# A change to a kernel

A Trainium2 kernel in raw Bass. Each change is traced through the code before it is run; then its result is given, and at the end why.

## The inputs

From the reference program:

~~~python
kernel_name = 'mk_xattn_ffn_d4_seqx_r4_9b000d'
~~~

The reference program's inputs, by name, type and shape:

~~~text
x: float32 [4, 512, 256]
ctx_1024: float32 [4, 512, 256]
fside_BxSxS2_0: float32 [4, 512, 512]
mask_1x1xSxS2_ik0: int32 [1, 1, 512, 512]
mask_1x1xSxS2_ic1: int32 [1, 1, 512, 512]
L0_xattn_wq: float32 [256, 256]
L0_xattn_bq: float32 [256]
L0_xattn_wk: float32 [256, 256]
L0_xattn_bk: float32 [256]
L0_xattn_wv: float32 [256, 256]
L0_xattn_bv: float32 [256]
L0_xattn_wo: float32 [256, 256]
L0_xattn_bo: float32 [256]
L0_ffn_gate_w: float32 [16, 256]
L0_ffn_w1: float32 [16, 256, 1024]
L0_ffn_w2: float32 [16, 1024, 256]
L1_xattn_w_q: float32 [256, 1024]
L1_xattn_b_q: float32 [1024]
L1_xattn_w_k: float32 [256, 1024]
L1_xattn_b_k: float32 [1024]
L1_xattn_w_v: float32 [256, 1024]
L1_xattn_b_v: float32 [1024]
L1_xattn_w_o: float32 [1024, 256]
L1_xattn_b_o: float32 [256]
L1_xattn_ln_g: float32 [256]
L1_xattn_ln_b: float32 [256]
L1_ffn_gate_w: float32 [32, 256]
L1_ffn_gate_b: float32 [32]
L1_ffn_w1: float32 [32, 257, 1024]
L1_ffn_w2: float32 [32, 1025, 256]
L2_xattn_Wq: float32 [256, 256]
L2_xattn_Wkv: float32 [512, 256]
L2_xattn_Wo: float32 [256, 256]
L2_ffn_gate_w: float32 [256, 8]
L2_ffn_bias: float32 [8]
L2_ffn_up_w: float32 [8, 256, 1024]
L2_ffn_up_b: float32 [8, 1024]
L2_ffn_down_w: float32 [8, 1024, 256]
L2_ffn_down_b: float32 [8, 256]
L2_ffn_sw_up: float32 [256, 1024]
L2_ffn_sb_up: float32 [1024]
L2_ffn_sw_down: float32 [1024, 256]
L2_ffn_sb_down: float32 [256]
L3_xattn_Wk: float32 [256, 256]
L3_xattn_bk: float32 [256]
L3_xattn_Wv: float32 [256, 256]
L3_xattn_bv: float32 [256]
L3_xattn_Wo: float32 [256, 256]
L3_xattn_bo: float32 [256]
L3_xattn_gammas: float32 [16, 1, 1]
L3_ffn_U1: float32 [256, 64]
L3_ffn_V1: float32 [64, 1024]
L3_ffn_b1: float32 [1024]
L3_ffn_U2: float32 [1024, 64]
L3_ffn_V2: float32 [64, 256]
L3_ffn_b2: float32 [256]
~~~

## The kernel

This version passes the check below. Parts that the changes do not touch are left out, as marked.

~~~python
from contextlib import ExitStack
import numpy as np
import concourse.bass as bass
from concourse import mybir
F32 = mybir.dt.float32
BF16 = mybir.dt.bfloat16
I32 = mybir.dt.int32
U32 = mybir.dt.uint32
ALU = mybir.AluOpType
ACT = mybir.ActivationFunctionType
AX = mybir.AxisListType
ds = bass.ds
P = 128
B, S, D = 4, 512, 256
# ... lines 15 to 18 left out
H = 16
# ... lines 20 to 274 left out
def attention(c, tag, dk, qs, ks, vaug, o_dram, mask=None):
# ... lines 276 to 289 left out
    with ExitStack() as ctx:
# ... lines 291 to 320 left out
        with nc.Block() as block:
# ... lines 322 to 353 left out
            def _(pe):
# ... lines 355 to 393 left out
                def weigh(u, i):
                    pe.wait_ge(v_ready, u + 1)
                    wait_pos(pe, o_read, u)
                    for kt in range(TB):
                        if kt % 2 == 0:
                            pe.wait_ge(p_done, u * 2 + (kt // 2 + 1))
                        last = nc.tensor.matmul(op[0:VW, :], vst[:, i % 2, kt, :], pT[:, i % 2, kt, :],
                                                start=(kt == 0), stop=(kt == TB - 1))
                    last.then_inc(oT_done, 1)
                def turn_o(u, i):
                    pe.wait_ge(oT_copied, u + 1)
                    for t in range(TB):
                        last = nc.tensor.transpose(op[:, t * OW:(t + 1) * OW], oT[:, i % 2, t * P:(t + 1) * P],
                                                   c.ident[0:OW, 0:OW])
                    last.then_inc(o_done, 1)
                def body(u, i):
# ... lines 410 to 412 left out
                    if not first:
                        weigh(u + (-1), (i + 7) % 8)
# ... lines 415 to 417 left out
                    if not first:
                        turn_o(u + (-1), (i + 7) % 8)
# ... lines 420 to 423 left out
                weigh(U - 1, 7)
                turn_o(U - 1, 7)
# ... lines 426 to 440 left out
            def _(dve):
# ... lines 442 to 460 left out
                def normalise(u, i):
                    dve.wait_ge(o_done, u + 1)
                    o3 = op[:, 0:TB * OW].rearrange("p (t d) -> p t d", d=OW)[:, :, 0:VW]
                    if mask is not None:
                        dve.wait_ge(amv_done, u + 1)
                        nc.vector.tensor_tensor(amo[:, i % 2, :, :], o3, amv[:, i % 2, :, :], ALU.add
                                                ).then_inc(amo_done, 1)
                        dve.wait_ge(amo_done, u + 1)
                        o3 = amo[:, i % 2, :, :]
                    nc.vector.reciprocal(rden[:, i % 2, :], o3[:, :, dk]).then_inc(rden_done, 1)
                    dve.wait_ge(rden_done, u + 1)
                    if isinstance(u, int):
                        if u % H == 0 and u >= 2 * H:
                            dve.wait_ge(o_stored[(u // H) % 2], 16 * (u // H // 2))
                        to = osb[:, (u // H) % 2 * TB:(u // H) % 2 * TB + TB, (u % H) * dk:(u % H) * dk + dk]
                    else:
                        to = osb[:, ds((u // H) % 2 * TB, TB), ds((u % H) * dk, dk)]
                    nc.vector.tensor_tensor(to, o3[:, :, 0:dk],
                                            rden[:, i % 2, :].unsqueeze(2).to_broadcast([P, TB, dk]), ALU.mult
                                            ).then_inc(o_read, 1)
                def body(u, i):
# ... lines 482 to 484 left out
                    if not (isinstance(u, int) and u < 1):
                        normalise(u + (-1), (i + 7) % 8)
# ... lines 487 to 489 left out
                normalise(U - 1, 7)
            @block.scalar
            def _(act):
# ... lines 493 to 498 left out
                def body(u, i):
                    if not (isinstance(u, int) and u + 1 >= U):
                        rows(u + 1, (i + 1) % 8)
                    for j in range(2):
# ... lines 503 to 507 left out
                        if j == 0 and not (isinstance(u, int) and u < 1):
                            turned_copy(u + (-1), (i + 7) % 8)
                def turned_copy(u, i):
                    act.wait_ge(oT_done, u + 1)
                    wait_pos(act, o_done, u + (-1))
                    nc.scalar.copy(oT[0:VW, i % 2, :], op[0:VW, :]).then_inc(oT_copied, 1)
# ... lines 514 to 516 left out
                turned_copy(U - 1, 7)
# ... lines 518 to 736 left out
def pipelined_by(eng, total, m, body):
    rounds = (total - 4) // m
    for u in range(2):
        body(u, u % m)
    with eng.Fori(0, rounds) as r:
        for i in range(2, m + 2):
            body(r * m + i, i % m)
    for u in range(2 + rounds * m, total):
# ... lines 745 to 1032 left out
def expert_choice(c):
# ... lines 1034 to 1036 left out
    with ExitStack() as ctx:
# ... lines 1038 to 1104 left out
        with ExitStack() as ectx:
# ... lines 1106 to 1115 left out
            M = 6
            with nc.Block() as block:
                @block.sync
                def _(sp):
# ... lines 1120 to 1128 left out
                    pipelined_by(sp, E, M, body)
                @block.tensor
                def _(pe):
# ... lines 1132 to 1156 left out
                    def body(u, i):
                        up(u, i)
                        if not isinstance(u, int) or u > 0:
                            down(u + (-1), (i + M - 1) % M)
                    pipelined_by(pe, E, M, body)
                    down(E - 1, (E - 1) % M)
                @block.scalar
                def _(act):
# ... lines 1165 to 1168 left out
                    pipelined_by(act, E, M, body)
                @block.vector
                def _(dve):
# ... lines 1172 to 1176 left out
                    pipelined_by(dve, E, M, body)
# ... lines 1178 to 1545 left out
            def _(act):
                for b in range(B):
                    act.wait_ge(loaded[b], 16)
                    w = apart[:, b * TB:(b + 1) * TB, :]
                    nc.scalar.activation(w, w, ACT.Sigmoid).then_inc(sig_done, 1)
                for b in range(B):
                    act.wait_ge(sig_done, b + 1)
                    w = apart[:, b * TB:(b + 1) * TB, :]
                    nc.scalar.activation(w, w, ACT.Exp, scale=2.0).then_inc(exp_done, 1)
                act.wait_ge(e_asked, 1)
                nc.scalar.activation(e[:], low[:], ACT.Exp).then_inc(e_done, 1)
                act.wait_ge(l_asked, 1)
                nc.scalar.activation(low[:], e[:], ACT.Ln).then_inc(l_done, 1)
            @block.vector
            def _(dve):
                link = linker(dve, chain)
                dve.wait_ge(cl, 32)
                link(nc.vector.tensor_scalar(neg[:], gam[:], -1.0, None, ALU.mult))
                nc.vector.tensor_scalar(pos[:], gam[:], 0.0, None, ALU.max)
                nc.vector.tensor_tensor(low[:], gam[:], neg[:], ALU.min).then_inc(e_asked, 1)
                for b in range(B):
                    dve.wait_ge(exp_done, b + 1)
                    w = apart[:, b * TB:(b + 1) * TB, :]
                    nc.vector.tensor_tensor(w, w, distance[:], ALU.mult)
                dve.wait_ge(e_done, 1)
                nc.vector.tensor_scalar(e[:], e[:], 1.0, None, ALU.add).then_inc(l_asked, 1)
                dve.wait_ge(l_done, 1)
                link(nc.vector.tensor_tensor(pos[:], pos[:], low[:], ALU.add))
                nc.vector.tensor_tensor(g2[:], pos[:], pos[:], ALU.mult)
def distance_attention(c, tag, qs, ks, vaug, o_dram, mask, apart, g2):
    nc = c.nc
    dk = 16
    HD = H * dk
    VW = dk + 1
    OW = 65
    NP = B * H * TB // 2
    RING = 8
    M = 6
    QPART, KPART = [0, 0, 1, 1, 0, 2], [0, 1, 0, 1, 2, 0]
    ROWS = 6 * dk
    mq, am, vsum, row_mask = mask
    with ExitStack() as ctx:
        qst = c.sb(ctx, tag + "q_stack", [P, RING * S], BF16)
        kst = c.sb(ctx, tag + "k_stack", [P, RING * S], BF16)
        nm1 = c.sb(ctx, tag + "nm1", [P, M, 2], F32)
        nm1c = c.sb(ctx, tag + "nm1c", [P, M, 2], F32)
        ls, lc, rl, sc, mx2, nm2 = (c.sb(ctx, tag + n, [P, M, 2], F32) for n in ("l", "lc", "rl", "sc", "mx2",
                                                                                    "nm2"))
        ex = c.sb(ctx, tag + "first_exp", [P, 2, 2, S + 1], F32)
        fz = c.sb(ctx, tag + "fade", [P, M, 2, S], F32)
        zeros = c.sb(ctx, tag + "zeros", [P, S], F32)
        tiny = c.sb(ctx, tag + "tiny", [P, 1], F32)
        gate = c.sb(ctx, tag + "gate", [P, 1], F32)
        pT = c.sb(ctx, tag + "probs_T", [P, 2, TB, 2 * P], F32)
        vst = c.sb(ctx, tag + "v_unit", [P, 2, TB, VW], F32)
        amv = c.sb(ctx, tag + "amv", [P, 2, 2, VW], F32)
        amo = c.sb(ctx, tag + "amo", [P, 2, 2, VW], F32)
        rden = c.sb(ctx, tag + "rden", [P, 2, 2], F32)
        rdm = c.sb(ctx, tag + "rdm", [P, 2, 2], F32)
        oT = c.sb(ctx, tag + "oT", [OW, 2, 2 * P], F32)
        osb = c.sb(ctx, tag + "o_batch", [P, 2 * TB, HD], F32)
        sps = c.ps(ctx, tag + "scores", [P, 3, 2, 512], F32)
        tp = c.ps(ctx, tag + "probs_tp", [P, TB, P], F32)
        op = c.ps(ctx, tag + "o_acc", [P, 512], F32)
        names = ("group_ready s_done m_done nm_done e_done lc_done rl_done sc_done f_done y_done ln_done z_done "
                 "eff_done clip_done sf_done nm2_done p_done t_done t_copied oT_done oT_copied o_done o_read "
                 "v_ready amv_done amo_done rd_done rdm_done cleared").split()
        sm = {n: c.sem(tag + n) for n in names}
        group_loaded = [c.sem(f"{tag}group_loaded{i}") for i in range(2)]
        o_stored = [c.sem(f"{tag}o_stored{i}") for i in range(2)]
        (group_ready, s_done, m_done, nm_done, e_done, lc_done, rl_done, sc_done, f_done, y_done, ln_done, z_done,
         eff_done, clip_done, sf_done, nm2_done, p_done, t_done, t_copied, oT_done, oT_copied, o_done, o_read,
         v_ready, amv_done, amo_done, rd_done, rdm_done, cleared) = (sm[n] for n in names)
        vflat = vaug[:].rearrange("p t h d -> p (t h d)")
        q3 = qst[:].rearrange("p (h t) -> p h t", t=S)
        k3 = kst[:].rearrange("p (h t) -> p h t", t=S)
        def steps(eng, body):
            rounds = (NP - 2 - M) // M
            for p in range(M):
                body(p, p)
# ... lines 1626 to 1632 stand in the diff
        with nc.Block() as block:
            @block.sync
            def _(sp):
                def load_group(b, hg, wait):
                    half = hg % 2
                    if wait:
                        sp.wait_ge(s_done, wait)
                    for r in range(6):
                        for st, parts, src in ((q3, QPART, qs), (k3, KPART, ks)):
                            sp.dma_start(st[r * dk:(r + 1) * dk, 4 * half:4 * half + 4, :],
                                         src[parts[r], 4 * hg * dk:4 * (hg + 1) * dk, b * S:(b + 1) * S].rearrange(
                                             "(h r) t -> r h t", r=dk)).then_inc(group_loaded[half], 16)
                for g in range(4 * B):
                    load_group(g // 4, g % 4, 8 * (g - 1) if g >= 2 else 0)
                    if g >= 1:
                        sp.wait_ge(group_loaded[(g - 1) % 2], 12 * 16 * ((g - 1) // 2 + 1))
                        sp.sem_inc(group_ready, 1)
                    if g >= 4 and g % 4 == 1:
                        b = g // 4 - 1
                        sp.wait_ge(o_read, 2 * H * (b + 1))
                        sp.dma_start(o_dram[b * S:(b + 1) * S, :].rearrange("(t p) d -> p t d", p=P),
                                     osb[:, (b % 2) * TB:(b % 2 + 1) * TB, :]).then_inc(o_stored[b % 2], 16)
                sp.wait_ge(group_loaded[1], 12 * 16 * 2 * B)
                sp.sem_inc(group_ready, 1)
                sp.wait_ge(o_read, 2 * H * B)
                sp.dma_start(o_dram[(B - 1) * S:B * S, :].rearrange("(t p) d -> p t d", p=P),
                             osb[:, TB:2 * TB, :]).then_inc(o_stored[1], 16)
                for i in range(2):
                    sp.wait_ge(o_stored[i], 16 * B // 2)
            @block.tensor
            def _(pe):
                def scores(p, i):
                    pe.wait_ge(group_ready, p // 8 + 1)
                    wait_pos(pe, sf_done, p * 2 + (-4))
                    slot = (p // 2) % RING
                    for n in range(2):
                        t = 2 * (i % 2) + n
                        nc.tensor.matmul(sps[:, i % 3, n, :], qst[0:ROWS, ds(slot * S + t * P, P)],
                                         kst[0:ROWS, ds(slot * S, S)], start=True, stop=False)
                        last = nc.tensor.matmul(sps[:, i % 3, n, :], c.identb[:], mq[:, t, :], start=False, stop=True)
                    last.then_inc(s_done, 1)
                def turn_probs(p, i, n):
                    pe.wait_ge(p_done, p * 2 + (n + 1))
                    wait_pos(pe, t_copied, p * 2 + n)
                    for kt in range(TB):
                        last = nc.tensor.transpose(tp[:, kt, :], fz[:, i, n, kt * P:(kt + 1) * P], c.ident[:])
                    last.then_inc(t_done, 1)
                def weigh(p, i):
                    pe.wait_ge(v_ready, p + 1)
                    pe.wait_ge(t_copied, p * 2 + 2)
                    wait_pos(pe, o_read, p)
                    for kt in range(TB):
                        last = nc.tensor.matmul(op[0:VW, 0:2 * P], vst[:, i % 2, kt, :], pT[:, i % 2, kt, :],
                                                start=(kt == 0), stop=(kt == TB - 1))
                    last.then_inc(oT_done, 1)
                def turn_o(p, i):
                    pe.wait_ge(oT_copied, p + 1)
                    for n in range(2):
                        last = nc.tensor.transpose(op[:, n * OW:(n + 1) * OW], oT[:, i % 2, n * P:(n + 1) * P],
                                                   c.ident[0:OW, 0:OW])
                    last.then_inc(o_done, 1)
                def body(p, i):
                    j = (i - 2) % M
# ... lines 1696 to 1707 stand in the diff
            @block.gpsimd
            def _(pool):
                def distance(p, i):
                    pool.wait_ge(f_done, p * 2 + 2)
                    w = apart[:, ds((p // (2 * H)) * TB + 2 * (i % 2), 2), :]
                    nc.gpsimd.tensor_tensor(fz[:, i, :, :], fz[:, i, :, :], w, ALU.mult).then_inc(y_done, 1)
                def values(p, i):
                    wait_pos(pool, oT_done, p + (-1))
                    b, h = p // (2 * H), (p // 2) % H
                    nc.gpsimd.tensor_copy(vst[:, i % 2, :, :],
                                          vaug[:, ds(b * TB, TB), ds(h, 1), :].rearrange("p t o d -> p t (o d)")
                                          ).then_inc(v_ready, 1)
                    wait_pos(pool, amo_done, p + (-1))
                    vs = vsum[:, ds(b * (H * VW) + h * VW, VW)].unsqueeze(1).to_broadcast([P, 2, VW])
                    t = 2 * (i % 2)
# ... lines 1723 to 1732 stand in the diff
            def _(act):
                def first_exp(p, i):
                    act.wait_ge(nm_done, p + 1)
                    wait_pos(act, f_done, p * 2 + (-2))
                    for n in range(2):
                        nc.scalar.activation(ex[:, i % 2, n, 1:S + 1], sps[:, i % 3, n, :], ACT.Exp,
                                             bias=nm1c[:, i, n:n + 1], accum_out=ls[:, i, n:n + 1]).then_inc(e_done, 1)
                def fade(p, i):
                    act.wait_ge(y_done, p + 1)
                    act.wait_ge(sc_done, p + 1)
                    for n in range(2):
                        nc.scalar.activation(fz[:, i, n, :], fz[:, i, n, :], ACT.Ln, bias=tiny[:],
                                             scale=sc[:, i, n:n + 1]).then_inc(ln_done, 1)
                    act.wait_ge(ln_done, p * 2 + 2)
                    nc.scalar.activation(fz[:, i, :, :], fz[:, i, :, :], ACT.Exp, scale=0.5).then_inc(z_done, 1)
                    act.wait_ge(z_done, p + 1)
                    nc.scalar.activation(fz[:, i, :, :], fz[:, i, :, :], ACT.Exp, scale=-1.0).then_inc(eff_done, 1)
                def last_exp(p, i):
                    act.wait_ge(nm2_done, p + 1)
                    for n in range(2):
                        nc.scalar.activation(fz[:, i, n, :], fz[:, i, n, :], ACT.Exp, bias=nm2[:, i, n:n + 1]
                                             ).then_inc(p_done, 1)
                def turned_copy(p, i):
                    act.wait_ge(oT_done, p + 1)
                    wait_pos(act, o_done, p + (-1))
                    nc.scalar.copy(oT[0:VW, i % 2, :], op[0:VW, 0:2 * P]).then_inc(oT_copied, 1)
# ... lines 1759 to 1766 stand in the diff
                        last_exp(p + (-1), (i - 1) % M)
                nc.scalar.preload_act_table_set("natural_log_exp_and_others")
                act.wait_ge(cleared, 1)
                first_exp(0, 0)
                steps(act, body)
            @block.vector
            def _(dve):
                nc.vector.memset(oT[:], 0.0)
                nc.vector.memset(zeros[:], 0.0)
                nc.vector.memset(ex[:, :, :, 0:1], 0.0)
                nc.vector.memset(tiny[:], 1e-18).then_inc(cleared, 1)
                dve.wait_ge(cleared, 1)
                def maxima(p, i):
                    dve.wait_ge(s_done, p + 1)
                    for n in range(2):
                        nc.vector.tensor_reduce(nm1[:, i, n:n + 1], sps[:, i % 3, n, :], AX.X, ALU.max, negate=True
                                                ).then_inc(m_done, 1)
                    dve.wait_ge(m_done, p * 2 + 2)
                    nc.vector.tensor_scalar(nm1c[:, i, :], nm1[:, i, :], -MASKED_L3 / 10, None, ALU.min
                                            ).then_inc(nm_done, 1)
                def behind(p, i):
                    dve.wait_ge(e_done, p * 2 + 2)
                    nc.vector.tensor_scalar(lc[:, i, :], ls[:, i, :], 1e-30, None, ALU.max).then_inc(lc_done, 1)
                    nc.vector.tensor_tensor_scan(fz[:, i, 0, :], ex[:, i % 2, 0, 0:S], zeros[:], 0.0, ALU.add, ALU.max
                                                 ).then_inc(f_done, 1)
                    dve.wait_ge(lc_done, p + 1)
                    nc.vector.reciprocal(rl[:, i, :], lc[:, i, :]).then_inc(rl_done, 1)
                    nc.vector.tensor_tensor_scan(fz[:, i, 1, :], ex[:, i % 2, 1, 0:S], zeros[:], 0.0, ALU.add, ALU.max
                                                 ).then_inc(f_done, 1)
                    dve.wait_ge(rl_done, p + 1)
                    nc.vector.tensor_scalar(sc[:, i, :], rl[:, i, :], g2[:, ds((p // 2) % H, 1)], None, ALU.mult
                                            ).then_inc(sc_done, 1)
                def faded(p, i):
                    dve.wait_ge(eff_done, p + 1)
                    nc.vector.tensor_scalar(fz[:, i, :, :], fz[:, i, :, :], 1e-5, None, ALU.max).then_inc(clip_done, 1)
                    dve.wait_ge(clip_done, p + 1)
                    nc.vector.memset(gate[:], 0.0)
                    for n in range(2):
                        nc.vector.tensor_tensor_reduce(fz[:, i, n, :], fz[:, i, n, :], sps[:, i % 3, n, :], 1.0, -3e38,
                                                       ALU.mult, ALU.max, mx2[:, i, n:n + 1]).then_inc(sf_done, 1)
                    dve.wait_ge(sf_done, p * 2 + 2)
                    nc.vector.tensor_scalar(nm2[:, i, :], mx2[:, i, :], -1.0, -MASKED_L3 * 1e-6, ALU.mult, ALU.min
                                            ).then_inc(nm2_done, 1)
                def copy_probs(p, i, n):
                    dve.wait_ge(t_done, p * 2 + (n + 1))
                    if n == 0:
                        wait_pos(dve, oT_done, p + (-1))
                    nc.vector.tensor_copy(pT[:, i % 2, :, n * P:(n + 1) * P], tp[:]).then_inc(t_copied, 1)
                def normalise(p, i):
                    dve.wait_ge(o_done, p + 1)
                    dve.wait_ge(amv_done, p + 1)
                    o3 = op[:, 0:2 * OW].rearrange("p (t d) -> p t d", d=OW)[:, :, 0:VW]
                    nc.vector.tensor_tensor(amo[:, i % 2, :, :], o3, amv[:, i % 2, :, :], ALU.add).then_inc(amo_done, 1)
                    dve.wait_ge(amo_done, p + 1)
                    nc.vector.reciprocal(rden[:, i % 2, :], amo[:, i % 2, :, dk]).then_inc(rd_done, 1)
                    dve.wait_ge(rd_done, p + 1)
                    t = 2 * (i % 2)
                    nc.vector.tensor_tensor(rdm[:, i % 2, :], rden[:, i % 2, :], row_mask[:, t:t + 2], ALU.mult
                                            ).then_inc(rdm_done, 1)
                    dve.wait_ge(rdm_done, p + 1)
                    b, h = p // (2 * H), (p // 2) % H
                    if isinstance(p, int):
                        if b >= 2 and h == 0 and t == 0:
                            dve.wait_ge(o_stored[b % 2], 16 * (b // 2))
                    to = osb[:, ds((b % 2) * TB + t, 2), ds(h * dk, dk)]
                    nc.vector.tensor_tensor(to, amo[:, i % 2, :, 0:dk],
                                            rdm[:, i % 2, :].unsqueeze(2).to_broadcast([P, 2, dk]), ALU.mult
                                            ).then_inc(o_read, 1)
                def body(p, i):
                    if there(p + (-1)):
                        faded(p + (-1), (i - 1) % M)
                    if there(p + (-2)):
# ... lines 1839 to 1848 stand in the diff
                maxima(1, 1)
                behind(0, 0)
                steps(dve, body)
def distance_layer(c):
    nc, dram = c.nc, c.dram
    tag = "L3x_"
    dk, HD, MT = 16, D, KD
    qs = c.scratch(tag + "q_parts", (3, HD, N), BF16)
    ks = c.scratch(tag + "k_parts", (3, HD, N), BF16)
    o_dram = c.scratch(tag + "o", (N, HD), F32)
    with ExitStack() as ctx:
        vaug = c.sb(ctx, tag + "v_aug", [P, NT, H, dk + 1], F32)
        mq = c.sb(ctx, tag + "mask_q", [P, TB, S], BF16)
        am = c.sb(ctx, tag + "all_masked", [P, TB], F32)
        vsum = c.sb(ctx, tag + "v_sum", [P, B * H * (dk + 1)], F32)
        row_mask = c.sb(ctx, tag + "row_mask", [P, TB], F32)
        apart = c.sb(ctx, tag + "apart", [P, NT, S], F32)
        g2 = c.sb(ctx, tag + "g2", [P, H], F32)
        loaded = c.sem(tag + "w_loaded")
        with ExitStack() as wctx:
            layer_norm(c, wctx, tag)
            wk = c.sb(wctx, tag + "wk", [P, KD, HD], F32)
            wv = c.sb(wctx, tag + "wv", [P, KD, HD], F32)
            bk = c.sb(wctx, tag + "bk", [P, MT], F32)
            bks = c.sb(wctx, tag + "bks", [P, MT], F32)
            bv = c.sb(wctx, tag + "bv", [1, HD], F32)
            mload = c.sem(tag + "mask_loaded")
            mi = c.sb(wctx, tag + "mask_i", [P, TB, S], I32)
            with nc.Block() as block:
                @block.sync
                def _(sp):
                    for w, n in ((wk, "L3_wkT"), (wv, "L3_wvT")):
                        sp.dma_start(w[:], dram[n].rearrange("(k p) n -> p k n", p=P)).then_inc(loaded, 16)
                    sp.dma_start(bk[:], dram["L3_bk"]).then_inc(loaded, 16)
                    sp.dma_start(bv[:], dram["L3_bv"]).then_inc(loaded, 16)
                    sp.dma_start(row_mask[:], dram["row_mask"]).then_inc(loaded, 16)
                    sp.dma_start(mi[:], dram["mask1"].rearrange("(t p) k -> p t k", p=P)).then_inc(mload, 16)
                @block.vector
                def _(dve):
                    dve.wait_ge(loaded, 16 * 5)
                    nc.vector.tensor_scalar(bks[:], bk[:], 0.25, None, ALU.mult)
                    dve.wait_ge(mload, 16)
                    nc.vector.tensor_scalar(mq[:], mi[:], 0.0, MASKED_L3, ALU.is_equal, ALU.mult)
            jobs = [(wk, m, c.xnT, bks[:, m:m + 1], 0.25, 0, m) for m in range(MT)]
            jobs += [(wk, m, c.ctxT, bk[:, m:m + 1], 1.0, 1, m) for m in range(MT)]
            project_split(c, ctx, tag, jobs, loaded, 5, (qs, ks))
            project_values(c, tag, wv, bv, vaug, dk, loaded, 5)
        prepare_all_masked(c, tag, dk, vaug, (mq, None, am, vsum))
        distance_weights(c, ctx, tag, apart, g2)
        distance_attention(c, tag, qs, ks, vaug, o_dram, (mq, am, vsum, row_mask), apart, g2)
    project_out(c, tag, HD, o_dram, "L3_woT", "L3_bo", None)
def store_output(c, out):
    nc = c.nc
    with ExitStack() as ctx:
        stored = c.sem("x_stored")
        with nc.Block() as block:
            @block.sync
            def _(sp):
                sp.dma_start(out.rearrange("(t p) d -> p t d", p=P), c.x[:]).then_inc(stored, 16)
                sp.wait_ge(stored, 16)
def build(nc, dram, out, layers):
    with ExitStack() as ctx:
        c = Core(nc, dram, ctx)
        load_resident(c)
        if "L0x" in layers:
            attention_layer(c, "L0x_", 16, ("L0_wqT", "L0_bq", "L0_wkT", "L0_bk", "L0_wvT", "L0_bv", "L0_woT",
                                            "L0_bo"), 0.25, mask=("mask0", "mask0T"))
            c.end_layer()
        if "L0f" in layers:
            top1_experts(c)
            c.end_layer()
        if "L1x" in layers:
            attention_layer(c, "L1x_", 64, ("L1_wq", "L1_bq", "L1_wk", "L1_bk", "L1_wv", "L1_bv", "L1_wo",
                                            "L1_bo"), 0.125, ln=("L1_ln_g", "L1_ln_b"))
            c.end_layer()
        if "L1f" in layers:
            expert_choice(c)
            c.end_layer()
        if "L2x" in layers:
            attention_layer(c, "L2x_", 16, ("L2_wqT", None, "L2_wkT", None, "L2_wvT", None, "L2_woT", None), 1.0,
# ... lines 1929 to 2017 left out
~~~

## The check

Each version is built for the chip and then run in the instruction-level simulator with its race detector on. The run must end, and the outputs must be finite and agree with the reference within bounds. A version can fail by a data race, a semaphore race, a deadlock, NaN or inf, wrong values, a read of memory that it has not written, or a refusal by the build. The simulator fills memory that was never written with NaN and refuses most reads of bytes that still belong to an earlier tile.

## Change 1, to the kernel above

~~~diff
--- before.py
+++ after.py
@@ -1626,7 +1626,7 @@
             with eng.Fori(0, rounds) as r:
                 for i in range(M, 2 * M):
                     body(r * M + i, i % M)
-            for p in range(M + rounds * M, NP + 3):
+            for p in range(M + rounds * M, NP + 4):
                 body(p, p % M)
         def there(p):
             return not isinstance(p, int) or 0 <= p < NP
@@ -1696,12 +1696,13 @@
                     if there(p + (-2)):
                         turn_probs(p + (-2), j, 0)
                     if there(p + (-3)):
-                        turn_o(p + (-3), (i - 3) % M)
+                        weigh(p + (-3), (i - 3) % M)
+                    if there(p + (-4)):
+                        turn_o(p + (-4), (i - 4) % M)
                     if there(p + 2):
                         scores(p + 2, (i + 2) % M)
                     if there(p + (-2)):
                         turn_probs(p + (-2), j, 1)
-                        weigh(p + (-2), j)
                 scores(0, 0)
                 scores(1, 1)
                 steps(pe, body)
@@ -1723,10 +1724,10 @@
                     nc.gpsimd.tensor_tensor(amv[:, i % 2, :, :], am[:, t:t + 2].unsqueeze(2).to_broadcast([P, 2, VW]),
                                             vs, ALU.mult).then_inc(amv_done, 1)
                 def body(p, i):
+                    if there(p + (-3)):
+                        values(p + (-3), (i - 3) % M)
                     if there(p + 1):
                         distance(p + 1, (i + 1) % M)
-                    if there(p + (-2)):
-                        values(p + (-2), (i - 2) % M)
                 distance(0, 0)
                 steps(pool, body)
             @block.scalar
@@ -1759,8 +1760,8 @@
                 def body(p, i):
                     if there(p + 1):
                         first_exp(p + 1, (i + 1) % M)
-                    if there(p + (-3)):
-                        turned_copy(p + (-3), (i - 3) % M)
+                    if there(p + (-4)):
+                        turned_copy(p + (-4), (i - 4) % M)
                     if there(p):
                         fade(p, i)
                     if there(p + (-1)):
@@ -1839,10 +1840,10 @@
                         copy_probs(p + (-2), (i - 2) % M, 0)
                     if there(p + 1):
                         behind(p + 1, (i + 1) % M)
-                    if there(p + (-3)):
-                        normalise(p + (-3), (i - 3) % M)
                     if there(p + 2):
                         maxima(p + 2, (i + 2) % M)
+                    if there(p + (-4)):
+                        normalise(p + (-4), (i - 4) % M)
                     if there(p + (-2)):
                         copy_probs(p + (-2), (i - 2) % M, 1)
                 maxima(0, 0)
~~~

### Trace

1. The diff, hunk by hunk.
   - `steps`: the unrolled tail ends at `NP + 4` instead of `NP + 3`.
   - Tensor body: `weigh` moves from p-2 (last in the body) to p-3 (after `turn_probs(.., 0)`). `turn_o` moves from p-3 to p-4 and stands after `weigh`. Both use `op`, `vst`, `pT`, `oT`, `oT_done`, `o_done`, `o_read`, `oT_copied`, `v_ready`.
   - Pool body: `values` moves from p-2 to p-3 and goes ahead of `distance` (`vst`, `amv`, `v_ready`, `amv_done`).
   - Scalar body: `turned_copy` moves from p-3 to p-4 (`oT`, `op`, `oT_copied`).
   - Vector body: `normalise` moves from p-3 to p-4 and goes behind `maxima(p + 2)` (`amo`, `rden`, `rdm`, `osb`, `o_read`).

2. Trip counts. `c.sb` shapes with TB tiles of P rows over S = 512 give TB = 4, so `NP = B * H * TB // 2` = 128. `rounds = (NP - 2 - M) // M` = 120 // 6 = 20. The prologue runs p = 0..5, the loop p = 6..125, and the tail p = 126..131. At p = 131 the index p-4 is 127, the last unit, so `turn_o`, `turned_copy` and `normalise` each run 128 times. Inside the loop p-4 is at least 2 and p+2 at most 127, so the always-true `there` for registers is sound. The range closes.

3. Slot indices. (i - 4) % M and (i - 3) % M for i in 6..11 are parities and ring slots of p-4 and p-3, since M is even. For p = 6 the value is i = 0 after `i % M`, so (0 - 4) % 6 = 2 = slot of unit 2. Correct.

4. Pool and probability buffers. Could `copy_probs(p-2, 0)` overwrite `pT` before `weigh` of the same parity has read it? For q = p-2 it waits `oT_done` ≥ q-1, which is the completion of `weigh(q-2)` = `weigh(p-4)`. The tensor queue issues that in body p-1, so the data is guarded and the wait can be met from an earlier body. `values(q)` waits for `oT_done` ≥ q-1 in the same way before it writes `vst`, and `amo_done` ≥ q-1 before `amv`. With q = p-3 the latter needs `normalise(p-5)`, one vector body earlier. Neither is a race.

5. `fz` ring. `turn_probs` still reads unit p-2 and `behind` writes unit p+1 in a ring of 6. The distance did not change, so nothing new arises.

6. `op` on the tensor queue. `weigh(q)` holds `wait_pos(pe, o_read, q)`, and `wait_pos` is in left-out lines. Its uses (`t_copied, p * 2 + n`, `o_done, p + (-1)`) read as a wait for at least that value, skipped when it is not positive. `o_read` is incremented once per `normalise`. So `weigh(q)` needs `normalise(q-1)` finished, because both units share the one `op` tile.
   - Before the change the body ran `turn_o(p-3)` and later `weigh(p-2)`: the transposes of unit q-1 were issued before the wait of unit q.
   - Now the body runs `weigh(p-3)` and then `turn_o(p-4)`: the transposes of unit q-1 are issued after the wait of unit q.

7. First trips by hand on the tensor queue.
   - Body 2: `turn_probs(0, 0)`, `scores(4)`, `turn_probs(0, 1)`. No `weigh`, since p-3 = -1.
   - Body 3: `turn_probs(1, 0)`, then `weigh(0)`. It waits `v_ready` ≥ 1 (pool body 3), `t_copied` ≥ 2 (vector body 2), and `o_read` at 0, which is skipped. It writes `op` and `oT_done` becomes 1. Then `scores(5)` and `turn_probs(1, 1)`.
   - Body 4: `turn_probs(2, 0)`, then `weigh(1)`. It waits `v_ready` ≥ 2 and `t_copied` ≥ 4, both of which arrive: pool body 4 now has `values(1)` first, waiting on a value `oT_done` ≥ 0, and vector body 3 ends with `copy_probs(1, 1)`. Next it waits `o_read` ≥ 1.

8. Can `o_read` reach 1? The only increment is at the end of `normalise(0)`, which starts with `dve.wait_ge(o_done, 1)`. `o_done` is incremented only by `turn_o(0)`. Under `p + (-4)` that is issued in tensor body 4, behind `weigh(1)` on the same queue. The scalar side does its part: `turned_copy(0)` in scalar body 4 sees `oT_done` = 1 and raises `oT_copied` to 1, but nobody consumes it. The Trainium skill (the PSUM page) says matmuls start and complete in program order and that the tensor queue's reordering only pulls weight loads ahead. It therefore does not let the transposes of `turn_o(0)` pass a semaphore wait in front of them.

9. A second cycle through the same wait. Vector body 4 now runs `maxima(6, 0)` ahead of `normalise(0)`. `maxima(6)` waits `s_done` ≥ 7, from `scores(6)` in tensor body 4, also behind `weigh(1)`. So the vector queue does not even reach `normalise(0)`; reaching it would not help, by step 8.

10. Would something fail before this point? In bodies 0 to 3 the only use of `op` is `weigh(0)`, followed by the scalar read under `oT_done` ≥ 1. `scores(p+2)` keeps its wait on `sf_done` ≥ 2p, for `faded(p-1)`. `oT` is zeroed before `cleared`, which the scalar queue waits for. No operand shape or memory changed, and no tile was added, so the build has no new operand to refuse. No unordered access shows up.

11. Weighing. The hang is certain on every schedule, since it comes from program order on the tensor queue: `weigh(1)` needs `o_read` ≥ 1, which needs `turn_o(0)`, which stands after it. No race or wrong value comes earlier. The one unseen piece is `wait_pos`, whose meaning is fixed by its many uses; were it no wait, `weigh(1)` would overwrite `op` and race. The forecast is a deadlock in body 4 of `distance_attention`.

Verdict before the run: it deadlocks (chance of passing: 2 in 100).

### Result

The version deadlocked.

~~~text
DeadlockException: Deadlock detected!
simulate(): machine quiescent with 30 timeline(s) still parked — deadlock:
  core 0 I-14870: parked on SemWait { wait: SyncWait { sync_type: semaphore, id: 237, ant_name: Some("L3x_s_done"), wait_mode: sem_ge_imm, wait_value: Some(8), wait_reg: None }, receive_overhead_ns: 0 }
  core 0 I-15164: parked on SemWait { wait: SyncWait { sync_type: semaphore, id: 103, ant_name: Some("L3x_o_read"), wait_mode: sem_ge_imm, wait_value: Some(1), wait_reg: None }, receive_overhead_ns: 29 }
  core 0 I-15736: parked on SemWait { wait: SyncWait { sync_type: semaphore, id: 106, ant_name: Some("L3x_amo_done"), wait_mode: sem_ge_imm, wait_value: Some(1), wait_reg: None }, receive_overhead_ns: 35 }
[cut]
~~~

## Trying a fix

Steps 8 and 9 found it: `L3x_o_read` at 1 is `weigh(1)`, ahead of `turn_o(0)` and `scores(6)`. `L3x_amo_done` at 1 is `values(2)`; `L3x_s_done` at 8 is `load_group` for g = 2. Both `turn_o(p-4)` and `scores(p+2)` must precede `weigh(p-3)`.

~~~diff
--- before.py
+++ after.py
@@ -1696,6 +1696,4 @@
                     if there(p + (-2)):
                         turn_probs(p + (-2), j, 0)
-                    if there(p + (-3)):
-                        weigh(p + (-3), (i - 3) % M)
                     if there(p + (-4)):
                         turn_o(p + (-4), (i - 4) % M)
@@ -1704,4 +1702,6 @@
                     if there(p + (-2)):
                         turn_probs(p + (-2), j, 1)
+                    if there(p + (-3)):
+                        weigh(p + (-3), (i - 3) % M)
                 scores(0, 0)
                 scores(1, 1)
~~~

In body p, `turn_o(p-4)` needs only `weigh(p-4)` from body p-1, and `scores(p+2)` releases `maxima`, so `normalise(p-4)` can raise `o_read` for the late `weigh(p-3)`. `copy_probs(p-2, 0)` asks for `weigh(p-4)`, also one body back. The store at g = 5 needs unit 31, in body 35, whose `scores(37)` uses a group already released. Buffer distances of two stay guarded by `oT_done` and `amo_done`. The remaining risk is an ordering hidden in the longer lag. Chance of passing: 90 in 100.

The patched version passed the check.

The pass confirms that both cycles are gone; no chip run was made. The patch cures the fault and keeps every delay, giving up only the early place of `weigh`, ahead of `turn_o`, `scores` and `turn_probs(.., 1)`. "Must precede" is too strong for `scores`: `normalise` ahead of `maxima` would also break that cycle. "Needs only" is false: `turned_copy(p-4)` stands behind `first_exp(p+1)`, whose `act.wait_ge(nm_done, p + 1)` asks for p+2, from vector body p-1.

## Why change 1 failed

A queue held at a wait cannot issue the later instruction that would satisfy it; this follows from the code and the deadlock. Before the change, `turn_o(p + (-3))` and `scores(p + 2)` both stood before `weigh(p + (-2))`. The Trainium skill's PSUM page has matmuls in program order, with only weight loads pulled ahead, so a chip would hang too (not run).

The trace in hindsight. The forecast was right. Steps 6 to 8 decided it. Step 9 found the second cycle, which stands on its own: with `turn_o` moved just ahead of `weigh` and nothing else changed, `normalise(0)` would still sit behind `maxima(6)`. The patched version has neither cycle, because its `weigh` stands last in the tensor body.

The counts 128 units, 20 rounds and tail 126 to 131 recompute, though TB = 4 in step 2 rests on a left-out definition. Steps 6 and 11 took the meaning of `wait_pos` from its uses; the parked waits for `L3x_o_read` and `L3x_amo_done` settle that it waits on the value it is given, which removes the race alternative of step 11. Step 11 calls `wait_pos` the one unseen piece, but TB is unseen too. The list after "Both use" in step 1 holds only for the two stages together: of its names, `weigh` and `turn_o` share only `op`.

To carry over. When a pipeline stage is moved on in-order queues and its stages share one buffer such as `op`, trace by hand the first body where both stages exist. Check that nothing on which the release of the buffer depends stands behind the wait that needs the release, either directly on that queue or through a wait on another queue.
